# A change to a kernel

A Trainium2 kernel in Tile. Each change is traced through the code before it is run; then its result is given, and at the end why.

## The inputs

From the reference program:

~~~python
kernel_name = 'mk_decoder_postln_d2_seqx_r4_3867a3'
~~~

The reference program's inputs, by name, type and shape:

~~~text
x: float32 [4, 512, 512]
ctx_512: float32 [4, 512, 128]
L0_attn_Wq: float32 [512, 512]
L0_attn_bq: float32 [512]
L0_attn_Wk: float32 [512, 512]
L0_attn_bk: float32 [512]
L0_attn_Wv: float32 [512, 512]
L0_attn_bv: float32 [512]
L0_attn_Wo: float32 [512, 512]
L0_attn_bo: float32 [512]
L0_ffn_w_gate: float32 [2048, 512]
L0_ffn_w_up: float32 [2048, 512]
L0_ffn_w_down: float32 [512, 2048]
L1_attn_Wq: float32 [512, 512]
L1_attn_bq: float32 [512]
L1_attn_Wk: float32 [512, 512]
L1_attn_bk: float32 [512]
L1_attn_Wv: float32 [512, 512]
L1_attn_bv: float32 [512]
L1_attn_Wo: float32 [512, 512]
L1_attn_bo: float32 [512]
L1_xattn_Wq: float32 [128, 128]
L1_xattn_Wk: float32 [128, 128]
L1_xattn_gamma_raw: float32 []
L1_ffn_router_w: float32 [16, 512]
L1_ffn_router_bias: float32 [16]
L1_ffn_Wu: float32 [16, 512, 256]
L1_ffn_Wg: float32 [16, 512, 256]
L1_ffn_Wd: float32 [16, 256, 512]
L1_ffn_Su: float32 [1, 512, 512]
L1_ffn_Sg: float32 [1, 512, 512]
L1_ffn_Sd: float32 [1, 512, 512]
~~~

## The kernel

This version passes the check below.

~~~python
import math
from contextlib import ExitStack
import numpy as np
import concourse.bass as bass
import concourse.tile as tile
from concourse import mybir
from concourse.bass import ts
from concourse.masks import make_causal_mask, make_identity
from concourse._compat import with_exitstack
F32 = mybir.dt.float32
BF16 = mybir.dt.bfloat16
U32 = mybir.dt.uint32
AF = mybir.ActivationFunctionType
ALU = mybir.AluOpType
AX = mybir.AxisListType
PSUM = bass.MemoryType.PSUM
P = 128
B, S, D = 4, 512, 512
NT = S // P
NK = D // P
NE = 16
NF = 2048
TOPK = max(1, int(S * 0.3))
NEG = -1e30
LOWEST = -3.4028235e38
LN_EPS = 1e-5
Q_EPS = 1e-5
MAGIC = 12582912.0
@with_exitstack
def decoder_kernel(ctx: ExitStack, tc: tile.TileContext, a: dict, out: bass.AP):
    nc = tc.nc
    V, A, G, T = nc.vector, nc.scalar, nc.gpsimd, nc.tensor
    const = ctx.enter_context(tc.tile_pool(name="const", bufs=1))
    small = ctx.enter_context(tc.tile_pool(name="small", bufs=4))
    ps_sc = ctx.enter_context(tc.tile_pool(name="ps_sc", bufs=2, space=PSUM))
    ps_tp = ctx.enter_context(tc.tile_pool(name="ps_tp", bufs=2, space=PSUM))
    ps_mm = ctx.enter_context(tc.tile_pool(name="ps_mm", bufs=2, space=PSUM))
    def psum_pair():
        return ps_sc.tile([P, 2, 512], F32, tag="sc", name="sc")
    def psum_tp(dt=F32, n=4):
        return ps_tp.tile([P, n, P], dt, tag="tp", name="tp")
    def psum_mm():
        return ps_mm.tile([P, 512], F32, tag="mm", name="mm")
    ident = const.tile([P, P], F32, tag="ident", name="ident")
    make_identity(nc, ident)
    ident16 = const.tile([P, P], BF16, tag="ident16", name="ident16")
    make_identity(nc, ident16)
    mask16 = const.tile([P, P], BF16, tag="mask16", name="mask16")
    make_causal_mask(nc, mask16, NEG)
    eps_t = const.tile([P, 1], F32, tag="eps", name="eps_t")
    G.memset(eps_t, LN_EPS)
    ones = const.tile([P, P], F32, tag="ones", name="ones")
    G.memset(ones, 1.0)
    had = const.tile([P, P], F32, tag="had", name="had")
    nc.sync.dma_start(had, a["hadamard"])
    iota_i = const.tile([P, NE], mybir.dt.int32, tag="iotai", name="iota_i")
    G.iota(iota_i, pattern=[[1, NE]], base=0, channel_multiplier=0)
    iota = const.tile([P, NE], F32, tag="iota", name="iota")
    V.tensor_copy(iota, iota_i)
    thr = const.tile([P, B * NT], F32, tag="thr", name="thr")
    X = []
    for b in range(B):
        xb = const.tile([P, NT, D], F32, tag=f"x{b}", name=f"x{b}")
        X.append(xb)
    def load_x(b):
        nc.sync.dma_start(
            X[b], a["x"][ts(b, S), :].rearrange("(t p) d -> p t d", p=P)
        )
    def layernorm(b):
        st = small.tile([P, NT, 6], F32, tag="bst", name="bst")
        mv = small.tile([P, NT, 2], F32, tag="bmv", name="bmv")
        for i in range(NT):
            V.bn_stats(st[:, i, :], X[b][:, i, :])
            V.bn_aggr(mv[:, i, :], st[:, i, :])
        sd = small.tile([P, NT], F32, tag="bsd", name="bsd")
        A.activation(sd, mv[:, :, 1], AF.Sqrt, bias=eps_t)
        rs = small.tile([P, NT], F32, tag="brs", name="brs")
        V.reciprocal(rs, sd)
        for i in range(NT):
            V.tensor_scalar(
                X[b][:, i, :], X[b][:, i, :], mv[:, i, 0:1], rs[:, i : i + 1],
                ALU.subtract, ALU.mult,
            )
    def transposed(b, dst, scale=None):
        for i in range(NT):
            tp = psum_tp()
            for c in range(NK):
                T.transpose(tp[:, c, :], X[b][:, i, ts(c, P)], ident)
            if i % 2:
                A.activation(dst[:, :, ts(i, P)], tp, AF.Copy, scale=scale or 1.0)
            elif scale is None:
                V.tensor_copy(dst[:, :, ts(i, P)], tp)
            else:
                V.tensor_scalar(dst[:, :, ts(i, P)], tp, scale, None, ALU.mult)
    def attend(pools, npair, hd, causal, scores, values):
        pp, pt, po = pools
        nh = 2 * npair
        sums = small.tile([P, NT, nh], F32, tag="sums", name="sums")
        oT = po.tile([P, NK, S], F32, tag="oT", name="oT", bufs=1)
        per = P // (2 * hd)
        for hp in range(npair):
            prt = [pt.tile([P, NT, S], F32, tag="prt", name="prt") for _ in range(2)]
            for qt in range(NT):
                nkb = qt + 1 if causal else NT
                n = nkb * P
                sc = psum_pair()
                scores(sc, hp, qt, n)
                nm = small.tile([P, 2], F32, tag="nm", name="nm")
                V.tensor_reduce(nm, sc[:, :, :n], AX.X, ALU.max, negate=True)
                pr = pp.tile([P, 2, S], F32, tag="pr", name="pr")
                for j in range(2):
                    h = 2 * hp + j
                    A.activation(
                        pr[:, j, :n], sc[:, j, :n], AF.Exp,
                        bias=nm[:, j : j + 1], accum_out=sums[:, qt, h : h + 1],
                    )
                for j in range(2):
                    tp = psum_tp()
                    for kb in range(nkb):
                        T.transpose(tp[:, kb, :], pr[:, j, ts(kb, P)], ident)
                    if j == 0:
                        V.tensor_copy(prt[j][:, :nkb, ts(qt, P)], tp[:, :nkb, :])
                    else:
                        A.copy(prt[j][:, :nkb, ts(qt, P)], tp[:, :nkb, :])
            if hp % per == 0:
                o = psum_mm()
            values(o, hp, prt)
            if hp % per == per - 1:
                V.tensor_copy(oT[:, hp // per, :], o)
        ri = small.tile([P, NT, nh], F32, tag="ri", name="ri")
        V.reciprocal(ri, sums)
        for qt in range(NT):
            tp = psum_tp()
            for c in range(NK):
                T.transpose(tp[:, c, :], oT[:, c, ts(qt, P)], ident)
            oc = po.tile([P, D], F32, tag="oc", name="oc")
            V.tensor_tensor(
                oc.rearrange("p (h e) -> p h e", e=hd),
                tp.rearrange("p c (h e) -> p (c h) e", e=hd),
                ri[:, qt, :].unsqueeze(2).to_broadcast([P, nh, hd]),
                ALU.mult,
            )
            yield qt, oc
    def self_attention(pre, first):
        HD = 32
        scale = 1.0 / math.sqrt(HD)
        with tc.tile_pool(name=pre + "w", bufs=1) as wp, tc.tile_pool(
            name=pre + "xt", bufs=2
        ) as xp, tc.tile_pool(name=pre + "qkv", bufs=2) as qp, tc.tile_pool(
            name=pre + "p", bufs=3
        ) as pp, tc.tile_pool(name=pre + "pt", bufs=4) as pt, tc.tile_pool(
            name=pre + "o", bufs=2
        ) as po:
            w = {}
            bias = {}
            for k in "qkvo":
                if k in "qk":
                    bias[k] = wp.tile([P, NK], F32, tag="b" + k, name=pre + "b" + k)
                    nc.scalar.dma_start(bias[k], a[f"{pre}_attn_b{k}"])
                else:
                    bias[k] = wp.tile([P, D], F32, tag="b" + k, name=pre + "b" + k)
                    nc.scalar.dma_start(
                        bias[k], a[f"{pre}_attn_b{k}"].partition_broadcast(P)
                    )
                w[k] = wp.tile([P, NK, D], F32, tag="w" + k, name=pre + "w" + k)
                nc.scalar.dma_start(
                    w[k], a[f"{pre}_attn_W{k}"].rearrange("(c p) o -> p c o", p=P)
                )
            for b in range(B):
                xt = xp.tile([P, NK, S], F32, tag="xt", name="xt")
                if first:
                    nc.sync.dma_start(
                        xt, a["xT"][:, ts(b, S)].rearrange("(c p) t -> p c t", p=P)
                    )
                    load_x(b)
                else:
                    transposed(b, xt)
                G.tensor_tensor(
                    X[b], X[b], bias["o"].unsqueeze(1).to_broadcast([P, NT, D]), ALU.add
                )
                qT = qp.tile([P, NK, S], F32, tag="qT", name="qT")
                kT = qp.tile([P, NK, S], F32, tag="kT", name="kT")
                vv = qp.tile([P, NT, D], F32, tag="vv", name="vv")
                for f in range(NK):
                    pq, pk = psum_mm(), psum_mm()
                    for k, ps in (("q", pq), ("k", pk)):
                        for c in range(NK):
                            T.matmul(
                                ps, w[k][:, c, ts(f, P)], xt[:, c, :],
                                start=(c == 0), stop=(c == NK - 1),
                            )
                    V.tensor_scalar(
                        qT[:, f, :], pq, bias["q"][:, f : f + 1], scale, ALU.add, ALU.mult
                    )
                    A.activation(
                        kT[:, f, :], pk, AF.Identity, bias=bias["k"][:, f : f + 1]
                    )
                for t in range(NT):
                    pv = psum_mm()
                    for c in range(NK):
                        T.matmul(
                            pv, xt[:, c, ts(t, P)], w["v"][:, c, :],
                            start=(c == 0), stop=(c == NK - 1),
                        )
                    V.tensor_tensor(vv[:, t, :], pv, bias["v"], ALU.add)
                def scores(sc, hp, qt, n, qT=qT, kT=kT):
                    for j in range(2):
                        f, r = divmod(2 * hp + j, 4)
                        rows = slice(HD * r, HD * (r + 1))
                        T.matmul(
                            sc[:, j, :n], qT[rows, f, ts(qt, P)], kT[rows, f, :n],
                            start=True, stop=False,
                        )
                        T.matmul(
                            sc[:, j, n - P : n], ident16, mask16, start=False, stop=True
                        )
                def values(o, hp, prt, vv=vv):
                    for j in range(2):
                        h = 2 * hp + j
                        rows = slice(HD * (h % 4), HD * (h % 4 + 1))
                        for kb in range(NT):
                            T.matmul(
                                o[rows, kb * P :], vv[:, kb, ts(h, HD)],
                                prt[j][:, kb, kb * P :],
                                start=(kb == 0), stop=(kb == NT - 1),
                            )
                for qt, oc in attend((pp, pt, po), 8, HD, True, scores, values):
                    tp = psum_tp()
                    for c in range(NK):
                        T.transpose(tp[:, c, :], oc[:, ts(c, P)], ident)
                    ocT = po.tile([P, NK, P], F32, tag="ocT", name="ocT")
                    A.copy(ocT, tp)
                    pw = psum_mm()
                    for c in range(NK):
                        T.matmul(
                            pw, ocT[:, c, :], w["o"][:, c, :],
                            start=(c == 0), stop=(c == NK - 1),
                        )
                    V.tensor_tensor(X[b][:, qt, :], pw, X[b][:, qt, :], ALU.add)
                layernorm(b)
    def cross_attention(select):
        HD, NP = 16, 16
        with tc.tile_pool(name="ck", bufs=1) as kp, tc.tile_pool(
            name="cx", bufs=2
        ) as xp, tc.tile_pool(name="cp", bufs=3) as pp, tc.tile_pool(
            name="cpt", bufs=4
        ) as pt, tc.tile_pool(name="co", bufs=2) as po:
            kt = kp.tile([P, NK, 2, S], F32, tag="kt", name="kt")
            G.memset(kt, 0.0)
            vv = kp.tile([P, NT, 8, 2, 2 * HD], F32, tag="vv", name="vv")
            G.memset(vv, 0.0)
            ctxT = a["ctxT"].rearrange("(f k d) t -> k d f t", k=2, d=HD)
            for b in range(B):
                for r in range(4):
                    for j in range(2):
                        nc.sync.dma_start(
                            kt[32 * r + HD * j : 32 * r + HD * (j + 1), :, j, :],
                            ctxT[r // 2][:, :, ts(b, S)],
                        )
                cv = xp.tile([P, NT, P], F32, tag="cv", name="cv")
                nc.sync.dma_start(
                    cv, a["ctx"][ts(b, S), :].rearrange("(t p) d -> p t d", p=P)
                )
                for j in range(2):
                    G.tensor_copy(
                        vv[:, :, :, j, HD * j : HD * (j + 1)],
                        cv.rearrange("p t (g e) -> p t g e", e=HD),
                    )
                xt = xp.tile([P, NK, S], F32, tag="cxt", name="cxt")
                transposed(b, xt, 1.0 / math.sqrt(HD))
                def scores(sc, hp, qt, n, xt=xt):
                    f, r = divmod(hp, 4)
                    rows = slice(32 * r, 32 * (r + 1))
                    for j in range(2):
                        T.matmul(
                            sc[:, j, :], xt[rows, f, ts(qt, P)], kt[rows, f, j, :],
                            start=True, stop=True,
                        )
                def values(o, hp, prt, b=b):
                    r = hp % 4
                    for j in range(2):
                        for kb in range(NT):
                            T.matmul(
                                o[32 * r : 32 * (r + 1), :], vv[:, kb, hp // 2, j, :],
                                prt[j][:, kb, :],
                                start=(j + kb == 0), stop=(j == 1 and kb == NT - 1),
                            )
                    if r == 3:
                        select(b, hp // 4)
                for qt, oc in attend((pp, pt, po), NP, HD, False, scores, values):
                    G.tensor_tensor(X[b][:, qt, :], oc, X[b][:, qt, :], ALU.add)
                layernorm(b)
    def ternary(pool, stage, name, rows, cols):
        src = a[name].rearrange("(c p) o -> p c o", p=P)
        nc_, step = rows // P, 1024
        q = pool.tile([P, nc_, cols], BF16, tag=name, name=name + "_q")
        if cols >= step:
            pieces = [(slice(c, c + 1), ts(h, step)) for c in range(nc_) for h in range(cols // step)]
        else:
            k = step // cols
            pieces = [(slice(c, c + k), slice(0, cols)) for c in range(0, nc_, k)]
        def load(p):
            shape = src[:, p[0], p[1]].shape
            w = stage.tile(list(shape), F32, tag="w", name="w")
            nc.scalar.dma_start(w, src[:, p[0], p[1]])
            return w
        part = small.tile([P, len(pieces)], F32, tag="wpart", name="wpart")
        for n, p in enumerate(pieces):
            V.tensor_reduce(
                part[:, n : n + 1], load(p), AX.XY, ALU.add, apply_absolute_value=True
            )
        tot = small.tile([P, 1], F32, tag="wtot", name="wtot")
        V.tensor_reduce(tot, part, AX.X, ALU.add)
        ps = psum_mm()
        T.matmul(ps[:, :1], ones, tot, start=True, stop=True)
        mean = pool.tile([P, 1], F32, tag=name + "m", name=name + "_m")
        V.tensor_scalar(mean, ps[:, :1], 1.0 / (rows * cols), Q_EPS, ALU.mult, ALU.max)
        inv = small.tile([P, 1], F32, tag="winv", name="winv")
        V.reciprocal(inv, mean)
        for p in pieces:
            w = load(p)
            V.tensor_scalar(w, w, inv, MAGIC, ALU.mult, ALU.add)
            V.tensor_scalar(w, w, MAGIC - 1.0, MAGIC + 1.0, ALU.max, ALU.min)
            A.activation(q[:, p[0], p[1]], w, AF.Copy, bias=-MAGIC)
        return q, mean
    def quantized(x, t, q, c=1.0):
        m = small.tile([P, 1], F32, tag="qm", name="qm")
        V.tensor_reduce(m, x, AX.X, ALU.max, apply_absolute_value=True)
        V.tensor_scalar(m, m, c, Q_EPS, ALU.mult, ALU.max)
        r = small.tile([P, 1], F32, tag="qr", name="qr")
        V.reciprocal(r, m)
        V.tensor_scalar(r, r, 128.0, c, ALU.mult, ALU.mult)
        V.tensor_scalar(t, x, r, MAGIC, ALU.mult, ALU.add)
        V.tensor_scalar(q, t, MAGIC, 127.0, ALU.subtract, ALU.min)
        return m
    def ffn0(gate, up):
        NC = NF // P
        with tc.tile_pool(name="fw", bufs=1) as wp, tc.tile_pool(
            name="fst", bufs=2
        ) as sp, tc.tile_pool(name="fx", bufs=2) as xp, tc.tile_pool(
            name="fh", bufs=2
        ) as hp, tc.tile_pool(name="fy", bufs=5) as yp:
            (wg, mg), (wu, mu) = gate, up
            wd, md = ternary(wp, sp, "w_down", NF, D)
            def front(b, i):
                x = X[b][:, i, :]
                t = xp.tile([P, D], F32, tag="t", name="t")
                xq = xp.tile([P, D], BF16, tag="xq", name="xq")
                m = quantized(x, t, xq)
                tp = psum_tp(BF16)
                for c in range(NK):
                    T.transpose(tp[:, c, :], xq[:, ts(c, P)], ident16)
                xqT = xp.tile([P, NK, P], BF16, tag="xqT", name="xqT")
                V.tensor_copy(xqT, tp)
                sg = small.tile([P, 1], F32, tag="sg", name="sg")
                V.tensor_scalar(sg, m, mg, 1.0 / 128.0, ALU.mult, ALU.mult)
                su = small.tile([P, 1], F32, tag="su", name="su")
                V.tensor_scalar(su, m, mu, 1.0 / 128.0, ALU.mult, ALU.mult)
                y = yp.tile([P, NF], F32, tag="y", name="y")
                for f in range(NF // 512):
                    pp = psum_pair()
                    for j, w in enumerate((wg, wu)):
                        for c in range(NK):
                            T.matmul(
                                pp[:, j, :], xqT[:, c, :], w[:, c, ts(f, 512)],
                                start=(c == 0), stop=(c == NK - 1),
                            )
                    g = hp.tile([P, 512], F32, tag="g", name="g")
                    A.activation(g, pp[:, 0, :], AF.Silu, scale=sg)
                    h = hp.tile([P, 512], F32, tag="h", name="h")
                    V.scalar_tensor_tensor(h, pp[:, 1, :], su, g, ALU.mult, ALU.mult)
                    tp = psum_tp()
                    for c in range(4):
                        T.transpose(tp[:, c, :], h[:, ts(c, P)], ident)
                    hT = hp.tile([P, 4, P], F32, tag="hT", name="hT")
                    A.copy(hT, tp)
                    ph = psum_mm()
                    for c in range(4):
                        T.matmul(ph[:, ts(c, P)], hT[:, c, :], had, start=True, stop=True)
                    A.copy(y[:, ts(f, 512)], ph)
                return y
            def back(b, i, y):
                x = X[b][:, i, :]
                k = P
                while k < NF:
                    z = yp.tile([P, NF], F32, tag="y", name="y")
                    yv, zv = (v.rearrange("p (a s k) -> p a s k", s=2, k=k) for v in (y, z))
                    V.tensor_tensor(zv[:, :, 0, :], yv[:, :, 0, :], yv[:, :, 1, :], ALU.add)
                    G.tensor_tensor(zv[:, :, 1, :], yv[:, :, 0, :], yv[:, :, 1, :], ALU.subtract)
                    y = z
                    k *= 2
                t2 = yp.tile([P, NF], F32, tag="y", name="y")
                yq = hp.tile([P, NF], BF16, tag="yq", name="yq")
                m2 = quantized(y, t2, yq, float(np.float32(1.0 / np.sqrt(NF))))
                sd = small.tile([P, 1], F32, tag="sd", name="sd")
                V.tensor_scalar(sd, m2, md, 1.0 / 128.0, ALU.mult, ALU.mult)
                yqT = hp.tile([P, NC, P], BF16, tag="yqT", name="yqT")
                for half in range(2):
                    tp = psum_tp(BF16, 8)
                    for c in range(8):
                        T.transpose(tp[:, c, :], yq[:, ts(8 * half + c, P)], ident16)
                    V.tensor_copy(yqT[:, ts(half, 8), :], tp)
                pd = psum_mm()
                for c in range(NC):
                    T.matmul(
                        pd, yqT[:, c, :], wd[:, c, :], start=(c == 0), stop=(c == NC - 1)
                    )
                V.scalar_tensor_tensor(x, pd, sd, x, ALU.mult, ALU.add)
                if i == NT - 1:
                    layernorm(b)
            waiting = None
            for b in range(B):
                for i in range(NT):
                    y = front(b, i)
                    if waiting:
                        back(*waiting)
                    waiting = b, i, y
            back(*waiting)
    class Similarities:
        def __init__(self, pool):
            self.pool, self.b = pool, None
            self.w = []
            for k in "qk":
                w = pool.tile([P, P], F32, tag="sw" + k, name="sw" + k)
                nc.sync.dma_start(w, a[f"L1_xattn_W{k}"])
                self.w.append(w)
        def tile(self, b, i):
            if self.b != b:
                self.b = b
                cT = self.pool.tile([P, S], F32, tag="scT", name="scT")
                nc.sync.dma_start(cT, a["ctxT"][:, ts(b, S)])
                self.qk = []
                for k in range(2):
                    ps = psum_mm()
                    T.matmul(ps, self.w[k], cT, start=True, stop=True)
                    t = self.pool.tile([P, S], F32, tag=f"sqk{k}", name=f"sqk{k}")
                    V.tensor_copy(t, ps)
                    self.qk.append(t)
            ps = psum_mm()
            T.matmul(ps, self.qk[0][:, ts(i, P)], self.qk[1], start=True, stop=True)
            s = self.pool.tile([P, S], F32, tag="sim", name="sim", bufs=2)
            A.activation(s, ps, AF.Copy, scale=float(np.float32(1.0 / (math.sqrt(32.0) * 4))))
            return s
    def select(sims, b, i):
        s = sims.tile(b, i)
        for n in range((TOPK - 1) // 8 + 1):
            m8 = small.tile([P, 8], F32, tag="m8", name="m8")
            V.max(m8, s)
            if n < (TOPK - 1) // 8:
                V.match_replace(s, m8, s, LOWEST)
        k = (TOPK - 1) % 8
        V.tensor_copy(thr[:, b * NT + i : b * NT + i + 1], m8[:, k : k + 1])
    def mix_adjacency():
        with tc.tile_pool(name="sims2", bufs=1) as sp, tc.tile_pool(name="adj", bufs=2) as ap:
            sims = Similarities(sp)
            gam = sp.tile([P, 1], F32, tag="gam", name="gam")
            nc.sync.dma_start(gam, a["gamma"].partition_broadcast(P))
            A.activation(gam, gam, AF.Sigmoid)
            half = sp.tile([P, 1], F32, tag="half", name="half")
            V.tensor_scalar(half, gam, 0.5, None, ALU.mult)
            rest = sp.tile([P, 1], F32, tag="rest", name="rest")
            V.tensor_scalar(rest, gam, -1.0, 2.0, ALU.mult, ALU.add)
            for b in range(B):
                adj = ap.tile([P, NT, S], F32, tag="adj", name="adj")
                for i in range(NT):
                    s = sims.tile(b, i)
                    sg = ap.tile([P, S], F32, tag="sg", name="sg")
                    A.activation(sg, s, AF.Sigmoid)
                    n = b * NT + i
                    V.scalar_tensor_tensor(
                        adj[:, i, :], s, thr[:, n : n + 1], sg, ALU.is_ge, ALU.mult
                    )
                for i in range(NT):
                    tp = psum_tp()
                    for c in range(NT):
                        T.transpose(tp[:, c, :], adj[:, c, ts(i, P)], ident)
                    u = ap.tile([P, S], F32, tag="u", name="u")
                    V.tensor_tensor(
                        u, tp.rearrange("p c t -> p (c t)"), adj[:, i, :], ALU.add
                    )
                    V.tensor_scalar(u, u, half, None, ALU.mult)
                    x = X[b][:, i, :]
                    V.scalar_tensor_tensor(x, x, rest, u, ALU.mult, ALU.add)
                layernorm(b)
    def experts():
        F = 256
        with tc.tile_pool(name="mx", bufs=1) as xp, tc.tile_pool(
            name="mw", bufs=3
        ) as wp, tc.tile_pool(name="mh", bufs=3) as hp:
            rw = xp.tile([P, NK, NE], F32, tag="rw", name="rw")
            nc.sync.dma_start(rw, a["router_w"].rearrange("(c p) e -> p c e", p=P))
            rb = xp.tile([P, NE], F32, tag="rb", name="rb")
            nc.sync.dma_start(rb, a["router_bias"].partition_broadcast(P))
            xT = []
            comb = xp.tile([P, B, NT, NE], F32, tag="comb", name="comb")
            def route(b):
                pl = psum_mm()
                lg = hp.tile([P, NT, NE], F32, tag="lg", name="lg")
                for i in range(NT):
                    for c in range(NK):
                        T.matmul(
                            pl[:, ts(i, NE)], xT[b][:, c, ts(i, P)], rw[:, c, :],
                            start=(c == 0), stop=(c == NK - 1),
                        )
                V.tensor_copy(lg, pl[:, : NT * NE].rearrange("p (i e) -> p i e", e=NE))
                nm = small.tile([P, NT], F32, tag="rm", name="rm")
                V.tensor_reduce(nm, lg, AX.X, ALU.max)
                ex = hp.tile([P, NT, NE], F32, tag="ex", name="ex")
                V.tensor_tensor(
                    ex, lg, nm.unsqueeze(2).to_broadcast([P, NT, NE]), ALU.subtract
                )
                A.activation(ex, ex, AF.Exp)
                V.tensor_tensor(
                    lg, lg, rb.unsqueeze(1).to_broadcast([P, NT, NE]), ALU.add
                )
                sel = hp.tile([P, NT, NE], F32, tag="sel", name="sel")
                for i in range(NT):
                    m8 = small.tile([P, 8], F32, tag="rm8", name="rm8")
                    V.max(m8, lg[:, i, :])
                    ix = small.tile([P, 8], U32, tag="rix", name="rix")
                    V.max_index(ix, m8, lg[:, i, :])
                    fx = small.tile([P, 8], F32, tag="rfx", name="rfx")
                    V.tensor_copy(fx, ix)
                    V.tensor_scalar(sel[:, i, :], iota, fx[:, 0:1], None, ALU.is_equal)
                    V.scalar_tensor_tensor(
                        sel[:, i, :], iota, fx[:, 1:2], sel[:, i, :], ALU.is_equal, ALU.add
                    )
                V.tensor_tensor(sel, sel, ex, ALU.mult)
                den = small.tile([P, NT], F32, tag="rden", name="rden")
                V.tensor_reduce(den, sel, AX.X, ALU.add)
                V.reciprocal(den, den)
                V.tensor_tensor(
                    comb[:, b], sel, den.unsqueeze(2).to_broadcast([P, NT, NE]), ALU.mult
                )
            for b in range(B):
                t = xp.tile([P, NK, S], F32, tag=f"xT{b}", name=f"xT{b}")
                transposed(b, t)
                xT.append(t)
                route(b)
            for e in [NE, NE + 1, *range(NE)]:
                if e < NE:
                    su, sg, sd = (a["W" + k][e] for k in "ugd")
                else:
                    cut = ts(e - NE, F)
                    su, sg, sd = a["Su"][:, cut], a["Sg"][:, cut], a["Sd"][cut, :]
                wu = wp.tile([P, NK, F], F32, tag="wu", name="wu")
                nc.sync.dma_start(wu, su.rearrange("(c p) f -> p c f", p=P))
                wg = wp.tile([P, NK, F], F32, tag="wg", name="wg")
                nc.sync.dma_start(wg, sg.rearrange("(c p) f -> p c f", p=P))
                wd = wp.tile([P, F // P, D], F32, tag="wd", name="wd")
                nc.sync.dma_start(wd, sd.rearrange("(c p) o -> p c o", p=P))
                for b in range(B):
                    h = hp.tile([P, F // P, S], F32, tag="h", name="h")
                    for f in range(F // P):
                        pp = psum_pair()
                        for j, w in enumerate((wu, wg)):
                            for c in range(NK):
                                T.matmul(
                                    pp[:, j, :], w[:, c, ts(f, P)], xT[b][:, c, :],
                                    start=(c == 0), stop=(c == NK - 1),
                                )
                        s = hp.tile([P, S], F32, tag="s", name="s")
                        A.activation(s, pp[:, 0, :], AF.Silu)
                        V.tensor_tensor(h[:, f, :], pp[:, 1, :], s, ALU.mult)
                    for i in range(NT):
                        po = psum_mm()
                        for f in range(F // P):
                            T.matmul(
                                po, h[:, f, ts(i, P)], wd[:, f, :],
                                start=(f == 0), stop=(f == F // P - 1),
                            )
                        x = X[b][:, i, :]
                        if e < NE:
                            V.scalar_tensor_tensor(
                                x, po, comb[:, b, i, e : e + 1], x, ALU.mult, ALU.add
                            )
                        else:
                            V.tensor_tensor(x, po, x, ALU.add)
            for b in range(B):
                layernorm(b)
                nc.sync.dma_start(out[b].rearrange("(t p) d -> p t d", p=P), X[b])
    self_attention("L0", True)
    with tc.tile_pool(name="tern", bufs=1) as qp:
        with tc.tile_pool(name="tst", bufs=2) as sp, tc.tile_pool(name="sims", bufs=1) as mp:
            gate = ternary(qp, sp, "w_gate", D, NF)
            up = ternary(qp, sp, "w_up", D, NF)
            sims = Similarities(mp)
            cross_attention(lambda b, i: select(sims, b, i))
        ffn0(gate, up)
    self_attention("L1", False)
    mix_adjacency()
    experts()
def _laid_out(i):
    c = np.ascontiguousarray
    x = i["x"].reshape(B * S, D)
    ctx = i["ctx_512"].reshape(B * S, P)
    m = {"x": c(x), "xT": c(x.T), "ctx": c(ctx), "ctxT": c(ctx.T)}
    for n in ("L0_attn", "L1_attn"):
        for k in "qkvo":
            m[f"{n}_W{k}"] = c(i[f"{n}_W{k}"].T)
            bias = i[f"{n}_b{k}"]
            m[f"{n}_b{k}"] = c(bias.reshape(NK, P).T) if k in "qk" else c(bias)
    for k in ("gate", "up", "down"):
        m[f"w_{k}"] = c(i[f"L0_ffn_w_{k}"].T)
    for k in "qk":
        m[f"L1_xattn_W{k}"] = c(i[f"L1_xattn_W{k}"].T)
    m["gamma"] = i["L1_xattn_gamma_raw"].reshape(1)
    m["router_w"] = c(i["L1_ffn_router_w"].T)
    m["router_bias"] = c(i["L1_ffn_router_bias"])
    for k in "ugd":
        m["W" + k] = c(i["L1_ffn_W" + k])
        m["S" + k] = c(i["L1_ffn_S" + k][0])
    h = np.ones((1, 1), np.float32)
    while h.shape[0] < P:
        h = np.block([[h, h], [h, -h]])
    m["hadamard"] = c(h)
    return m
def kernel(**inputs):
    import concourse.bacc as bacc
    from concourse.bass_utils import run_bass_kernel_spmd
    arrays = _laid_out({k: np.asarray(v) for k, v in inputs.items()})
    nc = bacc.Bacc("TRN2", target_bir_lowering=False, num_devices=1)
    aps = {}
    for name, v in arrays.items():
        dt = mybir.dt.from_np(v.dtype)
        aps[name] = nc.dram_tensor(f"in_{name}", v.shape, dt, kind="ExternalInput").ap()
    out = nc.dram_tensor("out_0", (B, S, D), F32, kind="ExternalOutput").ap()
    with tile.TileContext(nc) as tc:
        decoder_kernel(tc, aps, out)
    sent = {f"in_{name}": v for name, v in arrays.items()}
    r = run_bass_kernel_spmd(nc, [sent], core_ids=[0])
    return r.results[0]["out_0"]
~~~

## The check

Each version is built for the chip and then run in the instruction-level simulator with its race detector on. The run must end, and the outputs must be finite and agree with the reference within bounds. A version can fail by a data race, a semaphore race, a deadlock, NaN or inf, wrong values, a read of memory that it has not written, or a refusal by the build. The simulator fills memory that was never written with NaN and refuses most reads of bytes that still belong to an earlier tile. Tile gives a tile its slot at its first write; tiles of one tag take their slots in the order in which the code first writes them, while other ready work may be reordered; a deadlock over slots is found when the kernel is built.

## Change 1, to the kernel above

~~~diff
--- before.py
+++ after.py
@@ -142,15 +142,13 @@
             )
             yield qt, oc
     def self_attention(pre, first):
-        HD = 32
+        HD, NG, NJ = 32, 4, 4
         scale = 1.0 / math.sqrt(HD)
         with tc.tile_pool(name=pre + "w", bufs=1) as wp, tc.tile_pool(
-            name=pre + "xt", bufs=2
+            name=pre + "xt", bufs=1
         ) as xp, tc.tile_pool(name=pre + "qkv", bufs=2) as qp, tc.tile_pool(
-            name=pre + "p", bufs=3
-        ) as pp, tc.tile_pool(name=pre + "pt", bufs=4) as pt, tc.tile_pool(
-            name=pre + "o", bufs=2
-        ) as po:
+            name=pre + "pt", bufs=3
+        ) as pt, tc.tile_pool(name=pre + "o", bufs=2) as po:
             w = {}
             bias = {}
             for k in "qkvo":
@@ -166,7 +164,17 @@
                 nc.scalar.dma_start(
                     w[k], a[f"{pre}_attn_W{k}"].rearrange("(c p) o -> p c o", p=P)
                 )
-            for b in range(B):
+            pick1 = wp.tile([3 * NJ, NJ], F32, tag="pick1", name="pick1")
+            V.tensor_tensor(pick1, ident[: 3 * NJ, :NJ], ident[: 3 * NJ, NJ : 2 * NJ], ALU.add)
+            V.tensor_tensor(pick1, pick1, ident[: 3 * NJ, 2 * NJ : 3 * NJ], ALU.add)
+            pick = wp.tile([3 * NJ, NJ, P], BF16, tag="pick", name="pick")
+            V.tensor_copy(pick, pick1.unsqueeze(2).to_broadcast([3 * NJ, NJ, P]))
+            VA = []
+            for k in range(2):
+                t = wp.tile([P, NT, 4 * NG, 2 * HD], F32, tag=f"va{k}", name=f"va{k}")
+                G.memset(t, 1.0)
+                VA.append(t)
+            def project(b):
                 xt = xp.tile([P, NK, S], F32, tag="xt", name="xt")
                 if first:
                     nc.sync.dma_start(
@@ -180,7 +188,6 @@
                 )
                 qT = qp.tile([P, NK, S], F32, tag="qT", name="qT")
                 kT = qp.tile([P, NK, S], F32, tag="kT", name="kT")
-                vv = qp.tile([P, NT, D], F32, tag="vv", name="vv")
                 for f in range(NK):
                     pq, pk = psum_mm(), psum_mm()
                     for k, ps in (("q", pq), ("k", pk)):
@@ -202,32 +209,96 @@
                             pv, xt[:, c, ts(t, P)], w["v"][:, c, :],
                             start=(c == 0), stop=(c == NK - 1),
                         )
-                    V.tensor_tensor(vv[:, t, :], pv, bias["v"], ALU.add)
-                def scores(sc, hp, qt, n, qT=qT, kT=kT):
-                    for j in range(2):
-                        f, r = divmod(2 * hp + j, 4)
-                        rows = slice(HD * r, HD * (r + 1))
+                    V.tensor_tensor(
+                        VA[b % 2][:, t, :, :HD], pv.rearrange("p (h e) -> p h e", e=HD),
+                        bias["v"].rearrange("p (h e) -> p h e", e=HD), ALU.add,
+                    )
+                oc = po.tile([P, NT, D], F32, tag="oc", name="oc")
+                return qT, kT, VA[b % 2], oc
+            def maxima(g, qT, kT, nm):
+                for i in range(NT):
+                    n = (i + 1) * P
+                    for h in range(NJ // 2):
+                        sc = psum_pair()
+                        for j in range(2):
+                            r = 2 * h + j
+                            rows = slice(HD * r, HD * (r + 1))
+                            T.matmul(
+                                sc[:, j, :n], qT[rows, g, ts(i, P)], kT[rows, g, :n],
+                                start=True, stop=False,
+                            )
+                        for j in range(2):
+                            T.matmul(
+                                sc[:, j, n - P : n], ident16, mask16, start=False, stop=True
+                            )
+                        V.tensor_reduce(
+                            nm[:, i, 2 * h : 2 * h + 2], sc[:, :, :n], AX.X, ALU.max, negate=True
+                        )
+                    yield
+            def softmax(b, g, qT, kT, va, oc, nm):
+                parts = po.tile([P, NT, 3, NJ], BF16, tag="parts", name="parts")
+                rest = po.tile([P, NT, NJ], F32, tag="rest", name="rest")
+                V.tensor_copy(parts[:, :, 0, :], nm)
+                V.tensor_tensor(rest, nm, parts[:, :, 0, :], ALU.subtract)
+                V.tensor_copy(parts[:, :, 1, :], rest)
+                V.tensor_tensor(rest, rest, parts[:, :, 1, :], ALU.subtract)
+                V.tensor_copy(parts[:, :, 2, :], rest)
+                tp = psum_tp(BF16)
+                for i in range(NT):
+                    T.transpose(
+                        tp[: 3 * NJ, i, :], parts[:, i].rearrange("p k j -> p (k j)"), ident16
+                    )
+                nmT = po.tile([3 * NJ, S], BF16, tag="nmT", name="nmT")
+                A.copy(nmT, tp[: 3 * NJ].rearrange("p i t -> p (i t)"))
+                o = [psum_mm() for _ in range(2)]
+                for kb in range(NT):
+                    q = slice(kb * P, S)
+                    n = S - kb * P
+                    p = pt.tile([P, NJ, S], F32, tag="p", name="p")
+                    for h in range(NJ // 2):
+                        sc = psum_pair()
+                        for j in range(2):
+                            r = 2 * h + j
+                            rows = slice(HD * r, HD * (r + 1))
+                            T.matmul(
+                                sc[:, j, :n], kT[rows, g, ts(kb, P)], qT[rows, g, q],
+                                start=True, stop=False,
+                            )
+                        for j in range(2):
+                            T.matmul(
+                                sc[:, j, :n], pick[:, 2 * h + j, :], nmT[:, q],
+                                start=False, stop=False,
+                            )
+                            T.matmul(sc[:, j, :P], mask16, ident16, start=False, stop=True)
+                        A.activation(p[:, 2 * h : 2 * h + 2, :n], sc[:, :, :n], AF.Exp)
+                    for j in range(NJ):
+                        cols = slice(64 * (j % 2), 64 * (j % 2 + 1))
                         T.matmul(
-                            sc[:, j, :n], qT[rows, f, ts(qt, P)], kT[rows, f, :n],
-                            start=True, stop=False,
+                            o[j // 2][cols, q], va[:, kb, NJ * g + j, :], p[:, j, :n],
+                            start=(kb == 0), stop=(kb == NT - 1),
                         )
-                        T.matmul(
-                            sc[:, j, n - P : n], ident16, mask16, start=False, stop=True
-                        )
-                def values(o, hp, prt, vv=vv):
-                    for j in range(2):
-                        h = 2 * hp + j
-                        rows = slice(HD * (h % 4), HD * (h % 4 + 1))
-                        for kb in range(NT):
-                            T.matmul(
-                                o[rows, kb * P :], vv[:, kb, ts(h, HD)],
-                                prt[j][:, kb, kb * P :],
-                                start=(kb == 0), stop=(kb == NT - 1),
-                            )
-                for qt, oc in attend((pp, pt, po), 8, HD, True, scores, values):
+                    yield
+                for h in range(2):
+                    oT = po.tile([P, S], F32, tag="oT", name="oT")
+                    (V.tensor_copy if h else A.copy)(oT, o[h])
+                    tp = psum_tp()
+                    for i in range(NT):
+                        T.transpose(tp[:, i, :], oT[:, ts(i, P)], ident)
+                    tv = tp.rearrange("p i (j e) -> p i j e", e=2 * HD)
+                    ri = small.tile([P, NT, 2], F32, tag="ri", name="ri")
+                    V.reciprocal(ri, tv[:, :, :, HD])
+                    f = (NJ * g + 2 * h) * HD
+                    V.tensor_tensor(
+                        oc[:, :, f : f + 2 * HD].rearrange("p i (j e) -> p i j e", e=HD),
+                        tv[:, :, :, :HD], ri.unsqueeze(3).to_broadcast([P, NT, 2, HD]), ALU.mult,
+                    )
+                yield
+                if g < NG - 1:
+                    return
+                for i in range(NT):
                     tp = psum_tp()
                     for c in range(NK):
-                        T.transpose(tp[:, c, :], oc[:, ts(c, P)], ident)
+                        T.transpose(tp[:, c, :], oc[:, i, ts(c, P)], ident)
                     ocT = po.tile([P, NK, P], F32, tag="ocT", name="ocT")
                     A.copy(ocT, tp)
                     pw = psum_mm()
@@ -236,8 +307,21 @@
                             pw, ocT[:, c, :], w["o"][:, c, :],
                             start=(c == 0), stop=(c == NK - 1),
                         )
-                    V.tensor_tensor(X[b][:, qt, :], pw, X[b][:, qt, :], ALU.add)
+                    V.tensor_tensor(X[b][:, i, :], pw, X[b][:, i, :], ALU.add)
                 layernorm(b)
+            before = iter(())
+            for n in range(B * NG):
+                b, g = divmod(n, NG)
+                if g == 0:
+                    qT, kT, va, oc = project(b)
+                nm = po.tile([P, NT, NJ], F32, tag="nm", name="nm")
+                for _ in maxima(g, qT, kT, nm):
+                    next(before, None)
+                for _ in before:
+                    pass
+                before = softmax(b, g, qT, kT, va, oc, nm)
+            for _ in before:
+                pass
     def cross_attention(select):
         HD, NP = 16, 16
         with tc.tile_pool(name="ck", bufs=1) as kp, tc.tile_pool(
~~~

### Trace

1. The diff, hunk by hunk.
   - Constants and pools: `NG, NJ = 4, 4`. `xt` drops to one buffer, the `pp` pool goes, `pt` has 3 buffers, `po` keeps 2.
   - `pick1`, `pick` (12 rows, bf16) and two `VA` tiles [P,4,16,64] set to 1.0.
   - `project(b)`: the value projection goes into `VA[b % 2]`, columns `:HD`. `oc` becomes [P,NT,D].
   - `maxima`: score maxima with queries on partitions, in `sc` pairs.
   - `softmax`: transposed scores plus a K=12 matmul that adds the negative maxima, `Exp`, a value matmul with ones columns, normalisation, output projection.
   - Driver: `softmax` of group n-1 is interleaved with `maxima` of group n.

2. SBUF space in bytes per partition, small tiles rounded to 32.
   - `const` is 35040: X 32768 plus 2272.
   - `wp` is 32768 weights + 4096 + 64 biases + 32 + 1024 pick + 32768 VA = 70752.
   - `xt` is 8192; `qT` and `kT` are 4 x 8192 = 32768; `p` is 3 x 8192 = 24576.
   - `po` is 2 x (8192 + 96 + 64 + 1024 + 2048 + 2048 + 64) = 27072.
   - The sum is 198400. `small` is about 1696 x 4 = 6784, giving about 205184.
   - The Trainium skill's SBUF page puts usable space at about 208 KiB = 212992, so it fits with over 7 KiB spare.

3. PSUM: `sc` 2 x 2 banks, `tp` 2, `mm` 2, which is all 8. `[psum_mm() for _ in range(2)]` holds both `mm` slots through one softmax. Can `project` need one meanwhile? At g == 0, `project(b)` is emitted before the first `next(before)`, and generator n-1 writes its `o` only after that. `pw` comes after `(V.tensor_copy if h else A.copy)(oT, o[h])` has read both. No slot cycle.

4. Driver trips.
   - n=0: `before` is empty and `next(before, None)` returns None.
   - n=1: `maxima` yields 4 times, driving kb = 0..3 of softmax 0. The drain loop then normalises.
   - n=4: `project(1)` writes the second `qT`/`kT` slots and `VA[1]`, while softmax(0, g=3) still uses the first ones.
   - n=8: `project(2)` reuses slot 0. All readers for b=0 were emitted by the end of trip n=4.
   - n=15: the last drain finishes b=3.
   - `nm` has two slots for two live groups. `oc` is first written in softmax(b, 0), after batch b-2 is finished. Closed.

5. Unwritten reads. `VA` columns 32..63 stay 1.0 from `G.memset(t, 1.0)`, and columns :32 come from `project`. `p[:, j, :n]` is written by the two `Exp` calls over exactly :n. `tp[: 3 * NJ]` is written by four transposes of [128,12], and only those 12 rows are read. `nmT` is filled over all 512 columns. Closed.

6. Values.
   - `ident[:12, :4]` plus the blocks at 4 and 8 gives pick1[p, j] = 1 for p % 4 == j. `parts` flattens as k*4+j, so the pick matmul adds three bf16 pieces of -max for head j to every key row. Three bf16 pieces hold about 24 bits.
   - `T.matmul(sc[:, j, :P], mask16, ident16, ...)` gives mask16 transposed, which is right with keys on partitions. The first P columns are the diagonal block, as q starts at kb*P.
   - At kb=3, n=128: `o[..][cols, 384:512]` accumulates. At kb=0 the start covers 512 columns. j even and j odd use quadrants 0-1 and 2-3, so neither start clears the other's bits.
   - After the transpose, tv[..., 32] is the sum, at least about 1, and f = (4g+2h)*32 addresses two heads. Finite and correct.

7. Operand rules. Reciprocal and multiply take `tv` from PSUM and `ri` from SBUF, so one PSUM input. GpSimd touches only `VA` in SBUF and `X`. The matmuls stay within 512 columns and one bank each. `pick` and `nmT` both start at partition 0. No refusal appears.

8. TensorE writes into one bank. In `maxima`, h=1: the scores use rows 64..95 into bank 0 of `sc` and rows 96..127 into bank 1. The next writes are `ident16, mask16` with K=128, which need every row group. These do not run beside a 32-row tile that is still streaming.

9. The same question in `softmax`, h=0. Scores j=0 (rows 0..31, bank 0) and j=1 (rows 32..63, bank 1) are followed by `pick[:, 2 * h + j, :], nmT[:, q]` with K=12, partitions 0..11, into bank 0. This shares row group 0 with the first score, so it queues behind it. The K=128 mask follows, and then the j=1 pick into bank 1 comes after that full-array matmul. Ordered.

10. Now h=1. Scores: `rows` = 64..95 into bank 0, then 96..127 into bank 1. The next matmul is the pick for j=0, row group 0, into bank 0. No full-row matmul lies between. The fp32 score in row tile 64 and the bf16 pick in row tile 0 write the same bank and all four quadrants, the pick accumulating onto the score.
    - Is anything ordering them? Both are TensorE instructions on one `sc` tile with no other engine between them.
    - The Trainium skill's PSUM page says that different row tiles may not access one bank at the same time, that software must synchronise them, and that such writes raise a collision or give silently wrong sums. Tile gives two TensorE instructions queue order only, which is stated not to suffice across row tiles.
    - The tensor engine page says that matmuls of different row groups run concurrently, starting about 4 ns apart, while their ends keep program order. End order does not stop bank accesses in the same cycle.

11. A correction to the strength of step 10: the conflict assumes that K=12 is placed as a 32-row tile. If the builder gave that matmul the full array height, it would wait as the mask does. The lines pass no tile position. The 32-row reading fits the skill's account, where position follows the operands' start partition and strips are 32 rows.

12. Did the old code ever do this? Its score at any row tile was followed in the same bank only by the K=128 mask. Cross attention writes each `sc` bank once, and its `values` matmuls have K=128. The K=12 matmul is a new kind of neighbour, met at the first g, kb=0, h=1.

13. Weighing: space, slots, indices, masks and sums all close. The one open fault is the row-tile pair into one bank in step 10, with no wait between. It recurs for every kb and group, and would be reported as a PSUM bank conflict before any value is compared. The doubt left is how K=12 is placed and whether the detector follows row tiles. The forecast is a data race.

Verdict before the run: it fails with a data race (chance of passing: 42 in 100).

### Result

The version failed with a data race.

~~~text
PsumBankConflict: PSUM bank conflict (core 0): PE WRITE(sc_306) and the earlier PE WRITE(sc_306) both use PSUM bank 2, partitions 0-31, and nothing orders them: the earlier instruction is PE instruction #119 and engine PE is only synchronized with PE instructions through #118. PSUM collision: two Tensor Engine matmuls from different row tiles (stationary operands at SBUF partitions 64 and 0, tiling mode 32x128) write the same PSUM bank quadrant (partitions 0-127 and 0-127) without ordering. The PE array runs different row tiles of one tiling mode concurrently; on trn2 this is NRT error 1004 (PSUM_COLLISION) at 4 or more fp32 columns per matmul and silently wrong sums at 1-2 columns.
Prior Instruction I-307 :  PE Matmult out=[dt.float32@sc_306_set:[[1024, 128], [1, 512]]] in=[dt.float32@qT_144_set+131072:[[2048, 32], [1, 512]], dt.float32@kT_145_set+131072:[[2048, 32], [1, 128]]] start_tensor_calc=True stop_tensor_calc=False tile_size=(32, 128) tile_position=(64, 0) 
Current Instruction I-309 :  PE Matmult out=[dt.float32@sc_306_set:[[1024, 128], [1, 512]]] in=[dt.bfloat16@nmT_293_set:[[512, 12], [1, 512]], dt.bfloat16@pick_134_set+256:[[512, 12], [1, 128]]] start_tensor_calc=False stop_tensor_calc=False tile_size=(32, 128) tile_position=(0, 0) ldweights=False 
~~~

## Trying a fix

Step 10 found this fault. The earlier write, I-307, is the fp32 score at tile position (64, 0); I-309 is the bf16 pick at (0, 0), size (32, 128). Both use bank 2 through sc_306. Step 11's doubt is settled: K=12 takes a 32-row tile. A full-height matmul must separate them.

~~~diff
--- before.py
+++ after.py
@@ -266,9 +266,9 @@
                             )
                         for j in range(2):
+                            T.matmul(sc[:, j, :P], mask16, ident16, start=False, stop=False)
                             T.matmul(
                                 sc[:, j, :n], pick[:, 2 * h + j, :], nmT[:, q],
-                                start=False, stop=False,
-                            )
-                            T.matmul(sc[:, j, :P], mask16, ident16, start=False, stop=True)
+                                start=False, stop=True,
+                            )
                         A.activation(p[:, 2 * h : 2 * h + 2, :n], sc[:, :, :n], AF.Exp)
                     for j in range(NJ):
~~~

Each bank now receives score, K=128 mask, then pick, so a full-array matmul separates the two row tiles in both heads of every pair. The three terms and their columns stay the same, no tile grows, and the stop flag moves to the last write. Remaining risks are the detector's treatment of a change of tiling mode, and a later fault in values or slots that the early stop hid. A pass is likely. Chance of passing: 84 in 100.

The patched version failed with a data race.

~~~text
PsumBankConflict: PSUM bank conflict (core 0): PE WRITE(sc_306) and the earlier PE WRITE(sc_306) both use PSUM bank 2, partitions 0-31, and nothing orders them: the earlier instruction is PE instruction #121 and engine PE is only synchronized with PE instructions through #118. PSUM collision: two Tensor Engine matmuls from different row tiles (stationary operands at SBUF partitions 64 and 0, tiling mode 32x128) write the same PSUM bank quadrant (partitions 0-127 and 0-127) without ordering. The PE array runs different row tiles of one tiling mode concurrently; on trn2 this is NRT error 1004 (PSUM_COLLISION) at 4 or more fp32 columns per matmul and silently wrong sums at 1-2 columns. Order the two with a semaphore wait, or put them on different banks. (neuron-cc's scheduler fences such pairs, in a pass concourse does not run; Tile serializes the accesses to each PSUM bank.)
[cut]
~~~

### A second try, on top of the first

The first try took the right pair but its patch fell short. The same sc_306, bank 2 and row tiles 64 and 0 return, although a K=128 mask now stands between score and pick. The score is now PE #121, and PE is synchronized only through #118, so an intervening matmul is no ordering; the message asks for a semaphore wait or other banks within one tiling mode. The cause is the pick's height: `pick` and `nmT` have 3 * NJ = 12 rows, hence a 32x128 tile at row 0. At 128 rows the pick leaves that mode, like the mask that already follows scores in `maxima`. In `ident`, columns 0 to 11 are zero below row 11, so whole-height `pick1` pads itself. `nmT` needs rows 12 to 127 written too, here with zeros. The h=0, j=1 pair, rows 32 and 0, is mended by the same lines.

~~~diff
--- before.py
+++ after.py
@@ -165,9 +165,9 @@
                     w[k], a[f"{pre}_attn_W{k}"].rearrange("(c p) o -> p c o", p=P)
                 )
-            pick1 = wp.tile([3 * NJ, NJ], F32, tag="pick1", name="pick1")
-            V.tensor_tensor(pick1, ident[: 3 * NJ, :NJ], ident[: 3 * NJ, NJ : 2 * NJ], ALU.add)
-            V.tensor_tensor(pick1, pick1, ident[: 3 * NJ, 2 * NJ : 3 * NJ], ALU.add)
-            pick = wp.tile([3 * NJ, NJ, P], BF16, tag="pick", name="pick")
-            V.tensor_copy(pick, pick1.unsqueeze(2).to_broadcast([3 * NJ, NJ, P]))
+            pick1 = wp.tile([P, NJ], F32, tag="pick1", name="pick1")
+            V.tensor_tensor(pick1, ident[:, :NJ], ident[:, NJ : 2 * NJ], ALU.add)
+            V.tensor_tensor(pick1, pick1, ident[:, 2 * NJ : 3 * NJ], ALU.add)
+            pick = wp.tile([P, NJ, P], BF16, tag="pick", name="pick")
+            V.tensor_copy(pick, pick1.unsqueeze(2).to_broadcast([P, NJ, P]))
             VA = []
             for k in range(2):
@@ -249,6 +249,7 @@
                         tp[: 3 * NJ, i, :], parts[:, i].rearrange("p k j -> p (k j)"), ident16
                     )
-                nmT = po.tile([3 * NJ, S], BF16, tag="nmT", name="nmT")
-                A.copy(nmT, tp[: 3 * NJ].rearrange("p i t -> p (i t)"))
+                nmT = po.tile([P, S], BF16, tag="nmT", name="nmT")
+                G.memset(nmT, 0.0)
+                A.copy(nmT[: 3 * NJ], tp[: 3 * NJ].rearrange("p i t -> p (i t)"))
                 o = [psum_mm() for _ in range(2)]
                 for kb in range(NT):
~~~

Every pick now has K=128, so each bank of `sc` holds one 32-row score and then only full-height matmuls, the pattern that `maxima` already uses. The added rows contribute zero times zero. SBUF use is unchanged, since tiles reserve their bytes on all 128 partitions. The memset comes before the copy into the same `nmT`, which Tile orders. The remaining risk is a later fault that the early stop hid. Chance of passing: 86 in 100.

The patched version passed the check.

The run confirms that the full-height `pick` and `nmT` cure the fault in the check; the patched version was not run on a chip. `pick1`, `pick` and `nmT` grow from 12 to 128 rows, which takes no more bytes per partition, and the maxima still enter through a matmul. What is given up is any overlap of the picks with work in other row tiles. The first try's "A full-height matmul must separate them" is false: its own run failed with the mask between. That reordering stays in the patch, and no run shows that it is needed.

## Why change 1 failed

The rule is the Trainium skill's, on its PSUM page: different row tiles of one tiling mode must not write one bank at the same time, and software must order them. A full-height matmul issued between the two is not such an order in this check.

Before the change, a score shared its bank only with the K=128 mask, which runs in another tiling mode.

A run on a chip can be expected to fail too: for such concurrent writes the PSUM page measured error 1004 at 4 or more columns, and here `n` is at least 128.

The trace in hindsight. The forecast was right. Step 10 decided it by the row-64 score and the row-0 pick in one bank. Its remark that no full-row matmul lies between is true but did not matter: with the mask moved between them, the first try met the same conflict.

Step 9 is therefore false where it takes the full-array matmul before the j=1 pick of h=0 as what makes the pair "Ordered". Its score is in row tile 32 and its pick in row tile 0, so in this check that matmul orders nothing. The message names the pair at h=1 and not this one, which comes earlier in the code; the printed lines do not show whether some wait ordered it there.

The result settles step 11's doubt about how K=12 is placed and step 13's doubt whether the detector follows row tiles.

Step 7 is false where it says "GpSimd touches only `VA` in SBUF and `X`": it also reads `bias["o"]`, in SBUF, so legality is unaffected. Step 2's sum recounts to 205184 bytes, leaving about 7,600.

To carry over. When a change lets two matmuls that do not use the full array height write the same bank and quadrant of PSUM, accumulating or not, compare the start partitions of the two stationary operands. Different row tiles of one tiling mode need a cure such as a wait or an explicit drain between them, different banks, the same start partition for both, or full height for one of the two; TensorE queue order does not suffice, and in this check neither does a full-height matmul issued between them.
